# A change to a kernel

A Trainium2 kernel in raw Bass. Each change is traced through the code before it is run; then its result is given, and at the end why.

## The inputs

From the reference program:

~~~python
kernel_name = 'mk_gnn_resnorm_d2_gnn_r16_c14c93'
~~~

The reference program's inputs, by name, type and shape:

~~~text
x: float32 [6250, 16]
src: int32 [200000]
dst: int32 [200000]
edge_attr_16: float32 [200000, 16]
edge_attr_8: float32 [200000, 8]
node_vec1: float32 [6250, 1]
L0_gnn_W_msg_tp: float32 [16, 8, 16]
L0_gnn_W_msg_lin: float32 [16, 16]
L0_gnn_W_upd_tp: float32 [16, 16, 16]
L0_gnn_W_upd_lin: float32 [16, 16]
L1_gnn_W_msg: float32 [16, 256]
L1_gnn_b_msg: float32 [256]
L1_gnn_W_attn: float32 [16, 256]
L1_gnn_b_attn: float32 [256]
~~~

## The kernel

This version passes the check below. Parts that the changes do not touch are left out, as marked.

~~~python
from contextlib import ExitStack
import concourse.bass as bass
from concourse import mybir
F32 = mybir.dt.float32
F16 = mybir.dt.float16
BF16 = mybir.dt.bfloat16
I32 = mybir.dt.int32
ALU = mybir.AluOpType
ACT = mybir.ActivationFunctionType
AX = mybir.AxisListType.X
N = 6250
E = 200000
D = 16
DE = 8
P = 125
CH = E // P
J = 8
NBLK = CH // J
LO = 8
HI = -(-N // LO)
NB = -(-HI // 128)
NG = NB * LO
# ... lines 23 to 31 stand in the diff
TN = N // P
RN = 17
# ... lines 34 to 41 stand in the diff
REST = (N - FULL * 128 * LO) // LO
LAST = N - FULL * 128 * LO - REST * LO
# ... lines 44 to 48 left out
TOTAL_STEP = BLOCK_STEP + TN + 1 + 7
PAY_STEP = TOTAL_STEP + 6
# ... lines 51 to 57 stand in the diff
        def sb(name, shape, dt=F32):
            return ctx.enter_context(nc.sbuf_tensor(name, shape, dt))
        def sem(name):
# ... lines 61 to 67 stand in the diff
        gtab = nc.dram_tensor("gtab", (GP * NT, 4), F32, kind="Internal").ap()
        ident = sb("ident", [128, 128])
        ones = sb("ones", [128, 128])
        iota_i = sb("iota_i", [128, HI + 16], I32)
        iota_hi = sb("iota_hi", [128, HI], F16)
        iota_lo = sb("iota_lo", [128, LO])
        iota_p = sb("iota_p", [128, 3])
# ... lines 75 to 81 left out
        wul = sb("wul", [128, 128])
        w1 = sb("w1", [D + 1, D, 2, D])
        w1p = sb("w1p", [D + 1, 3, 2 * C], BF16)
        w1r = sb("w1r", [D + 1, 2 * C])
# ... lines 86 to 91 stand in the diff
        meta_step = sem("meta_step")
# ... lines 93 to 98 left out
        table_cleared = sem("table_cleared")
# ... lines 100 to 102 left out
        with ExitStack() as st:
            def tsb(name, shape, dt=F32):
                return st.enter_context(nc.sbuf_tensor(name, shape, dt))
# ... lines 106 to 109 left out
            m1 = tsb("m1", [GP, NT, MW], I32)
# ... lines 111 to 116 left out
            iota_n = tsb("iota_n", [128, TN + 1 + NT], I32)
            cnt = tsb("cnt", [P, 2, TN + 1])
            blkf = tsb("blkf", [P, TN + 1])
            blki = tsb("blki", [P, TN + 1], I32)
# ... lines 121 to 127 stand in the diff
            shift = tsb("shift", [128, 128])
            base = tsb("base", [128, 4])
            gt = tsb("gt", [GP, NT, 4])
            fill = tsb("fill", [GP, 4, NT])
# ... lines 132 to 135 left out
            tb = tsb("tb", [GP, NT])
            va = tsb("va", [GP, NT, J], BF16)
# ... lines 138 to 142 left out
            gtab_out = sem("gtab_out")
# ... lines 144 to 149 stand in the diff
            pb = st.enter_context(nc.psum_tensor("pb", [128, 2, 2, CUT], F32))
# ... lines 151 to 154 left out
            def _(sp):
                sp.dma_start(srci[:, :], src.rearrange("(p j) -> p j", p=P)).then_inc(index_in, 16)
                sp.dma_start(dsti[:, :], dst.rearrange("(p j) -> p j", p=P)).then_inc(index_in, 16)
                sp.wait_ge(consts_made, 15)
# ... lines 159 to 165 left out
                sp.dma_start(xa[REST:REST + 1, FULL, 0:LAST, :].rearrange("p l c -> p (l c)"),
                             x[N - LAST:N, :].rearrange("(p l) c -> p (l c)", l=LAST)).then_inc(inputs_in, 16)
# ... lines 168 to 182 left out
                for h in range(2):
                    sp.wait_ge(btab_out[h], 16 * ((NB + 1 - h) // 2))
# ... lines 185 to 190 stand in the diff
                for n in range(3):
                    sp.dma_start(w99[6 * D + n:6 * D + n + 1, :], w1p[D:D + 1, n, :]).then_inc(w99_in, 16)
# ... lines 193 to 204 stand in the diff
                g.memset(tri[:, :], 1.0).then_inc(zero_made, 1)
                g.memset(shift[:, :], 0.0).then_inc(zero_made, 1)
                g.wait_ge(zero_made, 3)
                g.affine_select(out=tri[:, :], in_=tri[:, :], compare_op=ALU.is_gt, fill=0.0, base=0,
                                pattern=[[1, 128]], channel_multiplier=-1).then_inc(consts_made, 1)
                g.affine_select(out=shift[:, :], in_=shift[:, :], compare_op=ALU.not_equal, fill=1.0, base=-1,
                                pattern=[[-1, 128]], channel_multiplier=1).then_inc(consts_made, 1)
                g.affine_select(out=ident[:, :], in_=ident[:, :], compare_op=ALU.not_equal, fill=1.0, base=0,
                                pattern=[[-1, 128]], channel_multiplier=1).then_inc(consts_made, 1)
                g.memset(ones[:, :], 1.0).then_inc(consts_made, 1)
                g.memset(xa[:, :, :, :], 0.0).then_inc(consts_made, 1)
                g.memset(wlin[:, :], 0.0).then_inc(consts_made, 1)
                g.memset(wul[:, :], 0.0).then_inc(consts_made, 1)
                g.memset(w0[:, :], 0.0).then_inc(consts_made, 1)
                g.memset(wu[:, :], 0.0).then_inc(consts_made, 1)
                g.memset(xt[:, :, :], 0.0).then_inc(consts_made, 1)
                g.memset(gt[:, :, :], -1.0).then_inc(consts_made, 1)
                for c in range(SEARCHES):
                    g.wait_ge(g_step, KNOWN_STEP[c] if c < 2 else BLOCK_STEP + (c - 1) * RN)
                    for i in range(RN):
                        n = c * RN + i
                        g.indirect_dma_start(near[:, c % 2, i, :], None, dst.rearrange("(b e) -> b e", e=SBL),
                                             bass.IndirectOffsetOnAxis(ap=blki[:, n:n + 1], axis=0)).then_inc(near_in[c], 16)
                g.wait_ge(g_step, PAY_STEP)
                g.wait_ge(gtab_set, 16)
                for n in range(TN):
                    g.indirect_dma_start(gtab, bass.IndirectOffsetOnAxis(ap=gidx[:, n:n + 1], axis=0), pay[:, n, :], None,
                                         bounds_check=GP * NT - 1, oob_is_err=False).then_inc(gtab_out, 16)
            @block.vector
            def _(v):
# ... lines 235 to 243 left out
                def link(ins):
                    count[0] += 1
                    ins.then_inc(g_step, 1)
                    v.wait_ge(g_step, count[0])
# ... lines 248 to 273 left out
                for n in range(TN + 1):
# ... lines 275 to 277 left out
                    note(v.scalar_tensor_tensor(out=junk[:, n % 2, 0:SBL], in0=near[:, n // RN % 2, n % RN, :], scalar=node[:, n:n + 1],
                                                in1=fone[:, 0:SBL], op0=ALU.is_lt, op1=ALU.mult,
                                                accum_out=cnt[:, 1, n:n + 1]))
# ... lines 281 to 287 stand in the diff
                link(v.tensor_scalar(ngi[:, :], ngi[:, :], 3, None, ALU.logical_shift_right))
                v.memset(junk[:, 0, 0:TN], 0.0)
                link(v.tensor_copy(num, ngi[:, :]))
                link(v.tensor_tensor_scan(run, junk[:, 0, 0:TN], num, 0.0, ALU.add, ALU.add))
# ... lines 292 to 298 left out
                v.tensor_copy(pay[:, :, 2], first[:, 1:])
                link(v.tensor_scalar(pay[:, :, 3], deg, base[0:P, 0:1], None, ALU.add))
                skip = float(GP * NT)
                link(v.tensor_scalar(deg, pay[:, :, 3], -skip, None, ALU.add))
# ... lines 303 to 308 stand in the diff
                v.wait_ge(w_step, 1)
                v.tensor_tensor(w1r[:, :], w1f, w1p[:, 0, :], ALU.subtract).then_inc(w_step, 1)
# ... lines 311 to 313 left out
                v.tensor_tensor(w1r[:, :], w1r[:, :], w1p[:, 1, :], ALU.subtract).then_inc(w_step, 1)
# ... lines 315 to 332 left out
                begin, nd, end, gfirst = (fill[:, i, :] for i in range(4))
                aa, lowest, d1, d2 = (ta[:, i, :] for i in range(4))
                mask = lambda lo, n: m1[:, :, lo:lo + n].bitcast(F32)
# ... lines 336 to 338 left out
                v.tensor_copy(m1[:, :, 0], lowest)
                v.tensor_tensor(d1, aa, lowest, ALU.subtract)
                link(v.tensor_tensor(d2, end, lowest, ALU.subtract))
                slot = iota_lo[:, 0:J].unsqueeze(1).to_broadcast([GP, NT, J])
# ... lines 343 to 365 stand in the diff
            @block.tensor
            def _(pe):
                pe.wait_ge(consts_made, 8)
# ... lines 369 to 371 left out
                pe.wait_ge(consts_made, 15)
# ... lines 373 to 389 left out
                pe.matmul(pg[:, 1, 0:1], tri[0:P, :], ngf[:, 2, TN - 1:TN], start=True, stop=True).then_inc(g_pe, 1)
# ... lines 391 to 397 left out
            def _(act):
                act.wait_ge(index_in, 32)
                act.copy(blk0[:, 3], bj(srci)).then_inc(meta_step, 1)
                act.wait_ge(consts_made, 15)
# ... lines 402 to 411 left out
        with ExitStack() as st:
            def tsb(name, shape, dt=F32):
                return st.enter_context(nc.sbuf_tensor(name, shape, dt))
            mt = tsb("mt", [P, 2, 4, J], I32)
# ... lines 416 to 425 left out
            res = tsb("res", [P, 2, J, D])
            ohl = tsb("ohl", [P, 2, J, LO], BF16)
# ... lines 428 to 435 stand in the diff
            gathered = [sem(f"l0_gathered{h}") for h in range(2)]
# ... lines 437 to 447 left out
            rows_made = sem("rows_made")
# ... lines 449 to 456 left out
            def _(sp):
                def load(k, h):
                    sp.dma_start(mt[:, h, :, :].rearrange("p a j -> p (a j)"),
                                 meta0.rearrange("p b c -> p (b c)")[:, bass.ds(k * 4 * J, 4 * J)]).then_inc(loaded[h], 16)
                    sp.dma_start(e8[:, h, :, :].rearrange("p j c -> p (j c)"),
                                 ea8.rearrange("(p j) c -> p (j c)", p=P)[:, bass.ds(k * J * DE, J * DE)]).then_inc(loaded[h], 16)
                    sp.dma_start(e16[:, h, :, :].rearrange("p j c -> p (j c)"),
                                 ea16.rearrange("(p j) c -> p (j c)", p=P)[:, bass.ds(k * J * D, J * D)]).then_inc(loaded[h], 16)
                def store(k, h):
                    sp.dma_start(etab.rearrange("(p j) c -> p (j c)", p=P)[:, bass.ds(k * J * (D + 1), J * (D + 1))],
                                 joined[:, h, :, :].rearrange("p j c -> p (j c)")).then_inc(join_out[h], 16)
                def next_pair(t):
                    for h in range(2):
                        sp.wait_ge(z_done, 2 * t + h + 1)
                        sp.nop(nofuse=True)
                        sp.wait_ge(hilo_done, 2 * t + h + 1)
                        sp.nop(nofuse=True)
                        sp.wait_ge(join_done, 2 * t + h + 1)
                        sp.nop(nofuse=True)
                        load(2 * t + h + 2, h)
                        store(2 * t + h, h)
# ... lines 478 to 498 stand in the diff
                    g.wait_ge(loaded[h], 48 * (t + 1))
                    if not isinstance(t, int):
                        g.wait_ge(msg_done, k - 1)
                    g.nop(nofuse=True)
# ... lines 503 to 513 stand in the diff
                    for h in range(2):
                        gather(2 * t + h, h, t)
            @block.vector
            def _(v):
                v.memset(zb[:, :], 0.0).then_inc(zeroed, 1)
                v.sem_inc(used, 2)
                def messages(k, h, t):
                    v.wait_ge(gathered[h], 16 * J * (t + 1))
                    z = bg[:, h, :, :].rearrange("p s (j h) -> p s j h", j=DE)
                    v.tensor_tensor(z, z, e8[:, h, :, :].unsqueeze(3).to_broadcast([P, J, DE, D]), ALU.mult).then_inc(z_done, 1)
                    v.wait_ge(z_done, k + 1)
                    v.tensor_copy(hilo[:, h, :, :], mt[:, h, 1:3, :]).then_inc(hilo_done, 1)
                    v.tensor_reduce(msg[:, h, :, :], bg[:, h, :, :].rearrange("p s (j h) -> p s h j", j=DE), AX,
                                    ALU.add).then_inc(msg_done, 1)
                    v.wait_ge(hilo_done, k + 1)
                    v.tensor_tensor(ohl[:, h, :, :], iota_lo[0:P, :].unsqueeze(1).to_broadcast([P, J, LO]),
                                    hilo[:, h, 1, :].unsqueeze(2).to_broadcast([P, J, LO]), ALU.is_equal).then_inc(ohl_done, 1)
                def stationaries(k, h):
                    v.wait_ge(used, k + 1)
                    v.wait_ge(act_done, 2 * k + 2)
                    v.tensor_tensor(res[:, h, :, :], sact[:, h, :, :], s1[:, h, :, :], ALU.subtract).then_inc(res_done, 1)
                    for i in range(J):
                        v.tensor_scalar(ohh[:, h, i, :], iota_hi[0:P, :], hilo[:, h, 0, i:i + 1], None,
                                        ALU.is_equal).then_inc(ohh_done, 1)
                        if i == 0:
                            v.wait_ge(res_done, k + 1)
                            v.tensor_copy(s2[:, h, :, :], res[:, h, :, :]).then_inc(s2_done, 1)
# ... lines 541 to 625 left out
        with ExitStack() as st:
            def tsb(name, shape, dt=F32):
                return st.enter_context(nc.sbuf_tensor(name, shape, dt))
# ... lines 629 to 671 left out
            def _(v):
# ... lines 673 to 698 left out
                base = layer_norm(v, n_step, 2)
                layer_norm_end(v, n_step, base, n_root)
            @block.scalar
            def _(act):
                act.wait_ge(u_done, NG // 2)
                act.activation(us[:, :, :, :], u[:, :, :, :], ACT.Silu, scale=float((D * D) ** -0.5)).then_inc(us_done, 1)
# ... lines 705 to 712 left out
        with ExitStack() as st:
            def tsb(name, shape, dt=F32):
                return st.enter_context(nc.sbuf_tensor(name, shape, dt))
            mt = tsb("mt1", [GP, U, MW], I32)
            edge = tsb("edge", [GP, U, J, D + 1], I32)
            xg = tsb("xg", [GP, 4, J, D])
            res = tsb("res1", [GP, 4, J, D])
            parts = tsb("parts", [GP, 4, J, 128], BF16)
            et = tsb("et", [KS, 2, J, 128], BF16)
            work = tsb("work", [GP, 4, J, D, 2, D])
            state = tsb("state", [GP, U, 3 * C])
            top = tsb("top1", [GP, 7, C])
            gap = tsb("gap", [GP, C])
            corr = tsb("corr", [GP, 4, C])
            carry = tsb("carry", [GP, 2, 2 * C])
            pt = st.enter_context(nc.psum_tensor("pt1", [128, 2, J, 128], BF16))
            pw = st.enter_context(nc.psum_tensor("pw", [128, 4, CUT], F32))
            ps = st.enter_context(nc.psum_tensor("ps", [128, 2, CUT], F32))
# ... lines 731 to 737 stand in the diff
            mid_cut = sem("l1_mid_cut")
# ... lines 739 to 743 left out
            masked = sem("l1_masked")
# ... lines 745 to 752 left out
            st_done = sem("l1_st_done")
# ... lines 754 to 756 left out
            def tile(t, q, off):
                m = q + off
                if isinstance(t, int) and not 0 <= U * t + m < NT:
                    return None
                return U * t + m, m % U, t + m // U
            def channels(t, a=None):
                return t.rearrange("p (i o) -> p i o", i=D) if a is None else t.rearrange("p (i a o) -> p i a o", i=D, a=a)
            def wait(eng, what, value):
                if not isinstance(value, int) or value > 0:
                    eng.wait_ge(what, value)
            def rounds(eng, body, before, after):
                for n in range(-before, U):
                    body(n // U, n % U)
                with eng.Fori(1, NT // U - 1) as t:
                    for q in range(U):
                        body(t, q)
                for n in range(NT - U, NT + after):
                    body(n // U, n % U)
            @block.sync
# ... lines 776 to 806 stand in the diff
                        g.tensor_tensor(parts[:, b % 4, :, 5 * D:6 * D], res[:, b % 4, :, :], parts[:, b % 4, :, 3 * D:4 * D],
                                        ALU.subtract).then_inc(low_cut, 1)
                    if at := tile(t, q, 2):
                        n, b, r = at
                        g.wait_ge(edge_in[b % 4], 16 * (2 * r + b // 4 + 1))
                        wait(g, w_used, 2 + H * (n - 3) if not isinstance(n, int) or n >= 4 else 0)
                        g.nop(nofuse=True)
                        for i in range(J):
                            g.indirect_dma_start(xg[:, b % 4, i, :], None, x1tab,
                                                 bass.IndirectOffsetOnAxis(ap=edge[:, b, i, D:D + 1], axis=0)).then_inc(x_in[b % 4], 16)
                    if at := tile(t, q, 5):
                        n, b, r = at
                        g.wait_ge(meta_in[b], 16 * (r + 1))
# ... lines 820 to 828 stand in the diff
                def body(t, q):
                    now, ahead = tile(t, q, 0), tile(t, q, 1)
                    if now:
                        n, b, r = now
                        act.wait_ge(gap_done, n + 1)
                        act.activation(corr[:, b % 4, :], gap[:, :], ACT.Exp).then_inc(corr_done, 1)
# ... lines 835 to 838 left out
                    if at := tile(t, q, 2):
                        n, b, r = at
                        act.wait_ge(turned, n + 1)
                        wait(act, w_made, J * (n - 1))
                        act.copy(et[:, b % 2, :, :], pt[0:KS, b % 2, :, :]).then_inc(et_copied, 1)
                    if ahead:
                        n, b, r = ahead
                        for i in range(J):
# ... lines 847 to 853 stand in the diff
                        act.copy(parts[:, b % 4, :, 3 * D:5 * D].rearrange("p j (a c) -> p j a c", a=2),
                                 res[:, b % 4, :, :].unsqueeze(2).to_broadcast([GP, J, 2, D])).then_inc(mid_cut, 1)
                    if at := tile(t, q, 4):
                        n, b, r = at
                        act.wait_ge(edge_in[b % 4], 16 * (2 * r + b // 4 + 1))
                        wait(act, turned, n - 3)
                        act.copy(parts[:, b % 4, :, 0:3 * D].rearrange("p j (a c) -> p j a c", a=3),
                                 edge[:, b, :, 0:D].bitcast(F32).unsqueeze(2).to_broadcast([GP, J, 3, D])).then_inc(high_cut, 1)
                    if at := tile(t, q, -1):
                        n, b, r = at
                        act.wait_ge(summed, n + 1)
                        act.copy(state[:, b, C:3 * C], ps[:, b % 2, :]).then_inc(st_done, 1)
                rounds(act, body, 4, 1)
            @block.tensor
            def _(pe):
                pe.wait_ge(primed, 2)
                def body(t, q):
                    def weigh(at, i):
                        n, b, r = at
                        if i % 2 == 0:
                            wait(pe, w_used, H * n + i // 2 + 1)
# ... lines 875 to 916 left out
            def _(v):
                v.sem_inc(w_used, 2)
                v.wait_ge(primed, 2)
                def word(b, i):
                    return mt[:, b, i:i + 1].bitcast(F32)
                def edges(at, i):
                    n, b, r = at
                    v.wait_ge(w_made, J * n + i + 2)
                    v.tensor_tensor(work[:, b % 4, i:i + 2, :, :, :].rearrange("p j i a o -> p (j i) (a o)"),
                                    pw[:, i % 4:i % 4 + 2, :].rearrange("p j (i c) -> p (j i) c", i=D),
                                    xg[:, b % 4, i:i + 2, :].rearrange("p j i -> p (j i)").unsqueeze(2).to_broadcast([GP, 2 * D, 2 * D]),
                                    ALU.mult).then_inc(w_used, 1)
                def maxima(at):
# ... lines 930 to 932 left out
                    v.wait_ge(masked, J * (n + 1))
                    v.tensor_tensor(out(0, 2), s[:, 0:2], s[:, 4:6], ALU.max)
                    v.tensor_tensor(out(2, 4), s[:, 2:4], s[:, 6:8], ALU.max).then_inc(chain, 1)
                    v.wait_ge(chain, MS * n + 1)
# ... lines 937 to 949 stand in the diff
                            s = work[:, b % 4, i:i + 2, :, 0, :]
                            ins = v.tensor_tensor(s, s, channels(state[:, b, 0:C]).unsqueeze(1).to_broadcast([GP, 2, D, D]),
                                                  ALU.subtract)
                        ins.then_inc(less, 1)
                def products(at, half):
                    n, b, r = at
                    v.wait_ge(exped, 2 * n + half + 1)
                    for i in range(half * H, (half + 1) * H, 2):
                        w = work[:, b % 4, i:i + 2, :, :, :]
                        ins = v.tensor_tensor(w[:, :, :, 1, :], w[:, :, :, 1, :], w[:, :, :, 0, :], ALU.mult)
                    ins.then_inc(p_done, 1)
                def carry_on(at):
                    n, b, r = at
                    v.wait_ge(corr_done, n + 1)
                    wait(v, st_done, n)
                    v.tensor_tensor(channels(carry[:, b % 2, :], 2), channels(state[:, (b - 1) % U, C:3 * C], 2),
                                    channels(corr[:, b % 4, :]).unsqueeze(2).to_broadcast([GP, D, 2, D]),
                                    ALU.mult).then_inc(carried, 1)
                def body(t, q):
# ... lines 969 to 981 left out
        with ExitStack() as st:
            def tsb(name, shape, dt=F32):
                return st.enter_context(nc.sbuf_tensor(name, shape, dt))
            ht = tsb("ht", [GP, 2, 3 * C])
# ... lines 986 to 993 left out
            run = tsb("run", [128, 4, 2 * GP])
            rows = tsb("rows", [GP, 2], I32)
            rowf = tsb("rowf", [GP, 4])
            pm = st.enter_context(nc.psum_tensor("pm", [128, 5, 4, 128], F32))
            ht_in = sem("ht_in")
            turned = sem("merge_turned")
            m_beside = sem("merge_m_beside")
            LAST_STEP = 22
            cs_made = sem("merge_cs_made")
# ... lines 1003 to 1009 left out
            def part(s, a, f):
                c = slice(f * 128, (f + 1) * 128)
# ... lines 1012 to 1022 stand in the diff
                    for f in range(4):
# ... lines 1024 to 1038 left out
            def _(v):
                for s in range(2):
# ... lines 1041 to 1052 stand in the diff
                v.wait_ge(turned, 1)
# ... lines 1054 to 1065 left out
                v.tensor_scalar(neg[:, :], neg[:, :], -BIG, None, ALU.mult).then_inc(step, 1)
# ... lines 1067 to 1075 left out
                v.tensor_tensor(wgt[:, :, :], cs[:, 0, :, :, :].rearrange("c f p s -> c f (p s)"), top[:, :, :],
                                ALU.subtract).then_inc(step, 1)
                v.wait_ge(step, 20)
                v.tensor_tensor(dec[:, :, 1:], dec[:, :, 1:], top[:, :, 1:], ALU.subtract).then_inc(step, 1)
                v.wait_ge(exped, 2)
                sums = cs[:, 1, :, :, :].rearrange("c f p s -> c f (p s)")
                v.tensor_tensor(sums, sums, wgt[:, :, :], ALU.mult).then_inc(weighed, 1)
# ... lines 1083 to 1091 left out
            def _(act):
                act.wait_ge(step, 21)
                act.activation(dec[:, :, :], dec[:, :, :], ACT.Exp).then_inc(exped, 1)
# ... lines 1095 to 1104 stand in the diff
            def tsb(name, shape, dt=F32):
                return st.enter_context(nc.sbuf_tensor(name, shape, dt))
            tab = tsb("tab", [128, 3, LO * D, 2, D])
            ft = tsb("ft", [128, NB, LO, D])
            row_in = [sem(f"row_in{b}") for b in range(NB)]
# ... lines 1110 to 1127 stand in the diff
                             y[:, 0:FULL, :, :].rearrange("p b l c -> p b (l c)")).then_inc(out_out, 16)
                sp.dma_start(out[nfull:nfull + REST * LO, :].rearrange("(p l) c -> p (l c)", l=LO),
                             y[0:REST, FULL, :, :].rearrange("p l c -> p (l c)")).then_inc(out_out, 16)
                sp.dma_start(out[N - LAST:N, :].rearrange("(p l) c -> p (l c)", l=LAST),
                             y[REST:REST + 1, FULL, 0:LAST, :].rearrange("p l c -> p (l c)")).then_inc(out_out, 16)
                sp.wait_ge(out_out, 48)
# ... lines 1134 to 1155 stand in the diff
                layer_norm_end(v, n_step, base, n_root)
# ... lines 1157 to 1165 stand in the diff
                act.wait_ge(n_step, 7)
# ... lines 1167 to 1187 left out
~~~

## The check

Each version is built for the chip and then run in the instruction-level simulator with its race detector on. The run must end, and the outputs must be finite and agree with the reference within bounds. A version can fail by a data race, a semaphore race, a deadlock, NaN or inf, wrong values, a read of memory that it has not written, or a refusal by the build. The simulator fills memory that was never written with NaN and refuses most reads of bytes that still belong to an earlier tile. The race detector takes semaphore waits and drains, with what follows from them, as order. Queue order serves between TensorE's matmuls and transposes, except in the row-tile case below; on another engine it does not order a compute instruction's write after an earlier compute instruction's read, whatever the distance. It also counts as data races, when nothing orders them, two engines on one PSUM bank and 32-partition quadrant, reads included; two matmuls from different row tiles of one tiling mode into one bank and quadrant; and two Pool instructions in which different Q7 cores both read or both write the same 16 partitions, the cores being counted from each operand's start partition. A wait on an engine's compute instruction covers its earlier compute instructions. Most reads of SBUF or PSUM bytes last written under another tensor's name are refused, padding included.

## Change 1, to the kernel above

~~~diff
--- before.py
+++ after.py
@@ -23,9 +23,6 @@
 NPAD = NB * 128 * LO
 HIP = NB * 128
 C = D * D
-HEAD, TAIL = NPAD, NPAD + 128
-ROWS = NPAD + 256
-SKIP = ROWS
 BIG = 1.0e38
 SMP = 4
 SBL = CH // SMP
@@ -34,8 +31,11 @@
 GP = 128
 NT = 240
 U = 8
-MW = 12
+MW = 10
 KS = 99
+EMPTY, NEUTRAL = GP * NT, GP * NT + 1
+ROWS = GP * NT + 2
+SKIP = ROWS
 assert GP * NT * J >= E + (J - 1) * N and NT % U == 0
 EPS = 1e-5
 FULL = N // (128 * LO)
@@ -51,7 +51,7 @@
 FILL_STEP = PAY_STEP + 5
 OVER_STEP = FILL_STEP + 2
 KEY_STEP = OVER_STEP + 1 + 4 + 3 + 1 + 2 + 2
-GROUP_STEPS = KEY_STEP + 5
+GROUP_STEPS = KEY_STEP + 6
 def gnn(nc, x, src, dst, ea16, ea8, node_vec1, Wmt, Wml, Wut, Wul, Wm, bm, Wa, ba, out):
     ctx = ExitStack()
     with ctx:
@@ -61,7 +61,9 @@
             return ctx.enter_context(nc.semaphore(name))
         btab = nc.dram_tensor("btab", (NPAD, DE * D), F32, kind="Internal").ap()
         x1tab = nc.dram_tensor("x1tab", (NPAD, D), F32, kind="Internal").ap()
-        rtab = nc.dram_tensor("rtab", (ROWS, 3 * C), F32, kind="Internal").ap()
+        smax = nc.dram_tensor("smax", (ROWS, C), F32, kind="Internal").ap()
+        ssum = nc.dram_tensor("ssum", (ROWS, 2 * C), F32, kind="Internal").ap()
+        lasttab = nc.dram_tensor("lasttab", (NPAD,), I32, kind="Internal").ap()
         meta0 = nc.dram_tensor("meta0", (P, NBLK, 4 * J), I32, kind="Internal").ap()
         etab = nc.dram_tensor("etab", (E, D + 1), I32, kind="Internal").ap()
         meta1 = nc.dram_tensor("meta1", (GP, NT, MW), I32, kind="Internal").ap()
@@ -86,6 +88,8 @@
         w99 = sb("w99", [KS, 2 * C], BF16)
         identb = sb("identb", [128, 128], BF16)
         ends = sb("ends", [GP, 8])
+        hrow = sb("hrow", [GP, 1], I32)
+        lasti = sb("lasti", [128, NB, LO], I32)
         consts_made = sem("consts_made")
         inputs_in = sem("inputs_in")
         index_in = sem("index_in")
@@ -121,7 +125,9 @@
             near = tsb("near", [P, 2, RN, SBL], I32)
             first = tsb("first", [P, TN + 1])
             ngi = tsb("ngi", [P, TN], I32)
-            ngf = tsb("ngf", [P, 4, TN])
+            ngf = tsb("ngf", [P, 6, TN])
+            lasto = tsb("lasto", [P, TN], I32)
+            pado = tsb("pado", [(NPAD - N) // 9, 9], I32)
             pay = tsb("pay", [P, TN, 4])
             gidx = tsb("gidx", [P, TN], I32)
             tri = tsb("tri", [128, 128])
@@ -144,6 +150,9 @@
             gtab_in = sem("gtab_in")
             g_pe = sem("group_pe")
             w_step = sem("w_step")
+            last_step = sem("last_step")
+            last_out = sem("last_out")
+            last_in = sem("last_in")
             w99_in = sem("w99_in")
             bst = tsb("bst", [128, 2, LO, DE * D])
             pt = st.enter_context(nc.psum_tensor("pt", [128, 2, CUT], F32))
@@ -185,6 +194,11 @@
                 sp.wait_ge(gtab_out, 16 * TN)
                 sp.dma_start(gt[:, :, :].rearrange("p t c -> p (t c)"),
                              gtab.rearrange("(p t) c -> p (t c)", p=GP)).then_inc(gtab_in, 16)
+                sp.wait_ge(last_step, 7)
+                sp.dma_start(lasttab[0:N].rearrange("(p t) -> p t", p=P), lasto[:, :]).then_inc(last_out, 16)
+                sp.dma_start(lasttab[N:NPAD].rearrange("(p t) -> p t", t=9), pado[:, :]).then_inc(last_out, 16)
+                sp.wait_ge(last_out, 32)
+                sp.dma_start(lasti[:, :, :], lasttab.rearrange("(b p l) -> p b l", p=128, l=LO)).then_inc(last_in, 16)
                 sp.wait_ge(w_step, 5)
                 for n, part in enumerate((0, 1, 2, 0, 1, 0)):
                     sp.dma_start(w99[n * D:(n + 1) * D, :], w1p[0:D, part, :]).then_inc(w99_in, 16)
@@ -193,12 +207,13 @@
                 sp.wait_ge(g_step, GROUP_STEPS)
                 sp.dma_start(meta1, m1[:, :, :]).then_inc(meta_out, 16)
                 sp.wait_ge(meta_out, 32)
+                sp.wait_ge(last_in, 16)
                 sp.wait_ge(w99_in, 16 * 9)
                 sp.wait_ge(inputs_in, 16 * (5 + 2 * LO + 4))
             @block.gpsimd
             def _(g):
                 g.iota(iota_i[:, 0:HI], [[1, HI]], base=0, channel_multiplier=0).then_inc(consts_made, 1)
-                g.iota(iota_i[:, HI:HI + 1], [[1, 1]], base=HEAD, channel_multiplier=1).then_inc(consts_made, 1)
+                g.iota(iota_i[:, HI:HI + 1], [[1, 1]], base=0, channel_multiplier=NT).then_inc(consts_made, 1)
                 g.iota(iota_n[:, 0:TN + 1], [[1, TN + 1]], base=0, channel_multiplier=TN).then_inc(consts_made, 1)
                 g.iota(iota_n[:, TN + 1:], [[1, NT]], base=0, channel_multiplier=NT).then_inc(consts_made, 1)
                 g.memset(ident[:, :], 0.0).then_inc(zero_made, 1)
@@ -281,7 +296,7 @@
                 v.wait_ge(g_step, count[0])
                 link(v.scalar_tensor_tensor(out=first[:, :], in0=blkf[:, :], scalar=float(SBL), in1=cnt[:, 1, :],
                                             op0=ALU.mult, op1=ALU.add))
-                deg, num, run, has = (ngf[:, i, :] for i in range(4))
+                deg, num, run, has, final, lastg = (ngf[:, i, :] for i in range(6))
                 link(v.tensor_tensor(deg, first[:, 1:], first[:, 0:TN], ALU.subtract))
                 link(v.tensor_scalar(deg, deg, float(J - 1), None, ALU.add))
                 link(v.tensor_copy(ngi[:, :], deg))
@@ -303,6 +318,18 @@
                 link(v.tensor_tensor(deg, deg, has, ALU.mult))
                 link(v.tensor_scalar(gidx[:, :], deg, skip, None, ALU.add))
                 assert count[0] == PAY_STEP
+                v.memset(pado[:, :], EMPTY).then_inc(last_step, 1)
+                v.tensor_scalar(final, first[:, 1:], float(E), None, ALU.is_ge).then_inc(last_step, 1)
+                v.tensor_scalar(lastg, run, base[0:P, 0:1], -1.0, ALU.add, ALU.add).then_inc(last_step, 1)
+                v.wait_ge(last_step, 3)
+                v.scalar_tensor_tensor(out=final, in0=final, scalar=float(GP * NT), in1=lastg, op0=ALU.mult,
+                                       op1=ALU.max).then_inc(last_step, 1)
+                v.wait_ge(last_step, 4)
+                v.tensor_scalar(final, final, float(GP * NT - 1), -float(EMPTY), ALU.min, ALU.add).then_inc(last_step, 1)
+                v.wait_ge(last_step, 5)
+                v.tensor_tensor(final, final, has, ALU.mult).then_inc(last_step, 1)
+                v.wait_ge(last_step, 6)
+                v.tensor_scalar(lasto[:, :], final, float(EMPTY), None, ALU.add).then_inc(last_step, 1)
                 w1f = w1[:, :, :, :].rearrange("k i a o -> k (i a o)")
                 v.wait_ge(inputs_in, 16 * (5 + 2 * LO + 4))
                 v.tensor_copy(w1p[:, 0, :], w1f).then_inc(w_step, 1)
@@ -343,23 +370,23 @@
                 v.tensor_tensor(va[:, :, :], slot, d1.unsqueeze(2).to_broadcast([GP, NT, J]), ALU.is_ge)
                 link(v.tensor_tensor(vb[:, :, :], slot, d2.unsqueeze(2).to_broadcast([GP, NT, J]), ALU.is_lt))
                 link(v.tensor_tensor(va[:, :, :], va[:, :, :], vb[:, :, :], ALU.mult))
-                v.tensor_scalar(mask(3, J), va[:, :, :], 3 * BIG, -3 * BIG, ALU.mult, ALU.add)
+                v.tensor_scalar(mask(2, J), va[:, :, :], 3 * BIG, -3 * BIG, ALU.mult, ALU.add)
                 v.memset(tb[:, 0:1], 1.0)
                 link(v.tensor_tensor(tb[:, 1:NT], nd[:, 1:NT], nd[:, 0:NT - 1], ALU.not_equal))
-                v.tensor_scalar(mask(2, 1)[:, :, 0], tb[:, :], -BIG, None, ALU.mult)
+                v.tensor_scalar(mask(1, 1)[:, :, 0], tb[:, :], -BIG, None, ALU.mult)
                 v.tensor_copy(ends[:, 0:1], nd[:, 0:1])
                 v.tensor_copy(ends[:, 1:2], nd[:, NT - 1:NT])
                 v.tensor_scalar(ends[:, 4:5], nd[:, 0:1], 1.0, None, ALU.add)
-                v.tensor_scalar(ends[:, 3:4], nd[:, 0:1], -1.0, iota_p[:, 0:1], ALU.mult, ALU.add)
-                v.tensor_scalar(iota_p[:, 1:2], iota_p[:, 0:1], 128.0, None, ALU.add)
                 link(v.tensor_scalar(d1, nd, nd[:, 0:1], None, ALU.is_equal))
                 assert count[0] == KEY_STEP
-                link(v.scalar_tensor_tensor(out=d1, in0=d1, scalar=ends[:, 3:4], in1=nd, op0=ALU.mult, op1=ALU.add))
-                link(v.tensor_scalar(d1, d1, -float(SKIP), None, ALU.add))
-                v.tensor_tensor(d2[:, 0:NT - 1], d1[:, 0:NT - 1], tb[:, 1:NT], ALU.mult)
-                link(v.tensor_scalar(d2[:, NT - 1:NT], iota_p[:, 1:2], -float(SKIP), None, ALU.add))
-                v.memset(m1[:, :, MW - 1], 0)
-                link(v.tensor_scalar(m1[:, :, 1], d2, float(SKIP), None, ALU.add))
+                v.tensor_tensor(ends[:, 6:7], ends[:, 0:1], ends[:, 1:2], ALU.is_equal)
+                link(v.tensor_reduce(ends[:, 3:4], d1, AX, ALU.add))
+                link(v.tensor_scalar(ends[:, 3:4], ends[:, 3:4], iota_p[:, 0:1], -1.0, ALU.add, ALU.add))
+                v.tensor_scalar(ends[:, 5:6], ends[:, 3:4], -1.0, float(NEUTRAL), ALU.mult, ALU.add)
+                link(v.tensor_scalar(iota_p[:, 1:2], iota_p[:, 0:1], float(NT - 1), None, ALU.add))
+                link(v.scalar_tensor_tensor(out=ends[:, 5:6], in0=ends[:, 5:6], scalar=ends[:, 6:7], in1=ends[:, 3:4],
+                                            op0=ALU.mult, op1=ALU.add))
+                link(v.tensor_copy(hrow[:, :], ends[:, 5:6]))
                 v.wait_ge(g_pe, 5)
                 link(v.tensor_scalar(ends[:, 2:3], pg[:, 0, 0:1], -1.0, None, ALU.add))
                 assert count[0] == GROUP_STEPS, count[0]
@@ -428,8 +455,7 @@
             stt = tsb("stt", [P, 2, 3, J, LO, D], BF16)
             ohh = tsb("ohh", [P, 2, J, HI], BF16)
             zb = tsb("zb", [P, CUT], BF16)
-            zrow = tsb("zrow", [128, 3 * C])
-            hrow = tsb("hrow", [128, 3 * C])
+            fixed = tsb("fixed", [1, 2, 3 * C])
             ohx = tsb("ohx", [P, 2, J, LO, D], BF16)
             pagg = st.enter_context(nc.psum_tensor("pagg", [128, 2, CUT], F32))
             loaded = [sem(f"l0_loaded{h}") for h in range(2)]
@@ -478,21 +504,17 @@
                 load(0, 0)
                 load(1, 1)
                 sp.wait_ge(rows_made, 4)
-                sp.dma_start(rtab[HEAD:HEAD + 128, :], hrow[:, :]).then_inc(table_cleared, 16)
-                sp.dma_start(rtab[TAIL:TAIL + 128, :], hrow[:, :]).then_inc(table_cleared, 16)
-                per = NPAD // 128
-                view = rtab[0:NPAD, :].rearrange("(p r) c -> p (r c)", p=128)
-                with sp.Fori(0, per) as t:
-                    next_pair(t)
-                    sp.dma_start(view[:, bass.ds(t * 3 * C, 3 * C)], zrow[:, :]).then_inc(table_cleared, 16)
-                with sp.Fori(per, NBLK // 2 - 1) as t:
+                for r in range(2):
+                    sp.dma_start(smax[EMPTY + r:EMPTY + r + 1, :], fixed[:, r, 0:C]).then_inc(table_cleared, 16)
+                    sp.dma_start(ssum[EMPTY + r:EMPTY + r + 1, :], fixed[:, r, C:3 * C]).then_inc(table_cleared, 16)
+                with sp.Fori(0, NBLK // 2 - 1) as t:
                     next_pair(t)
                 for h in range(2):
                     sp.wait_ge(join_done, NBLK - 1 + h)
                     store(NBLK - 2 + h, h)
                 for h in range(2):
                     sp.wait_ge(join_out[h], 16 * (NBLK // 2 + 1))
-                sp.wait_ge(table_cleared, 16 * (per + 2))
+                sp.wait_ge(table_cleared, 64)
             @block.gpsimd
             def _(g):
                 def gather(k, h, t):
@@ -503,11 +525,11 @@
                     for i in range(J):
                         g.indirect_dma_start(bg[:, h, i, :], None, btab,
                                              bass.IndirectOffsetOnAxis(ap=mt[:, h, 0, i:i + 1], axis=0)).then_inc(gathered[h], 16)
-                g.memset(zrow[:, :], 0.0).then_inc(rows_made, 1)
+                g.memset(fixed[:, :, :], 0.0).then_inc(rows_made, 1)
                 g.wait_ge(rows_made, 1)
-                g.memset(zrow[:, C:3 * C].rearrange("p (i a o) -> p i a o", i=D, a=2)[:, :, 0, :], 1.0).then_inc(rows_made, 1)
-                g.memset(hrow[:, 0:C], -BIG).then_inc(rows_made, 1)
-                g.memset(hrow[:, C:3 * C], 0.0).then_inc(rows_made, 1)
+                g.memset(fixed[:, 0, C:3 * C].rearrange("p (i a o) -> p i a o", i=D, a=2)[:, :, 0, :], 1.0).then_inc(rows_made, 1)
+                g.memset(fixed[:, 1, 0:C], -BIG).then_inc(rows_made, 1)
+                g.memset(fixed[:, 0, 0:C], 0.0).then_inc(rows_made, 1)
                 gather(0, 0, 0)
                 gather(1, 1, 0)
                 with g.Fori(1, NBLK // 2) as t:
@@ -731,7 +753,7 @@
             meta_in = [sem(f"l1_meta_in{q}") for q in range(U)]
             edge_in = [sem(f"l1_edge_in{q}") for q in range(4)]
             x_in = [sem(f"l1_x_in{q}") for q in range(4)]
-            scattered = [sem(f"l1_scattered{q}") for q in range(U)]
+            stored = [sem(f"l1_stored{q}") for q in range(U)]
             primed = sem("l1_primed")
             high_cut = sem("l1_high_cut")
             rest_cut = sem("l1_rest_cut")
@@ -776,31 +798,29 @@
             def _(sp):
                 def load(n, q):
                     sp.dma_start(mt[:, q, :], meta1.rearrange("p t c -> p (t c)")[:, bass.ds(n * MW, MW)]).then_inc(meta_in[q], 16)
+                def store(n, q):
+                    sp.wait_ge(st_done, n + 1)
+                    sp.nop(nofuse=True)
+                    sp.dma_start(ssum[0:GP * NT, :].rearrange("(p t) c -> p (t c)", p=GP)[:, bass.ds(n * 2 * C, 2 * C)],
+                                 state[:, q, C:3 * C]).then_inc(stored[q], 16)
+                    sp.dma_start(smax[0:GP * NT, :].rearrange("(p t) c -> p (t c)", p=GP)[:, bass.ds(n * C, C)],
+                                 state[:, q, 0:C]).then_inc(stored[q], 16)
                 for q in range(U):
                     load(q, q)
                 with sp.Fori(0, NT // U - 1) as t:
                     for q in range(U):
-                        sp.wait_ge(scattered[q], 16 * (t + 1))
-                        sp.nop(nofuse=True)
+                        store(U * t + q, q)
                         load(U * t + q + U, q)
+                for q in range(U):
+                    store(NT - U + q, q)
+                for q in range(U):
+                    sp.wait_ge(stored[q], 32 * (NT // U))
             @block.gpsimd
             def _(g):
                 g.memset(state[:, U - 1, :], 0.0).then_inc(primed, 1)
                 g.memset(parts[:, :, :, :], 1.0).then_inc(primed, 1)
                 g.wait_ge(primed, 2)
                 def body(t, q):
-                    if at := tile(t, q, -2):
-                        n, b, r = at
-                        g.wait_ge(st_done, n + 1)
-                        g.nop(nofuse=True)
-                        g.indirect_dma_start(rtab, bass.IndirectOffsetOnAxis(ap=mt[:, b, 1:2], axis=0),
-                                             state[:, b, :], None,
-                                             bounds_check=ROWS - 1, oob_is_err=False).then_inc(scattered[b], 16)
-                    if at := tile(t, q, 3):
-                        n, b, r = at
-                        g.wait_ge(high_cut, n + 1)
-                        g.tensor_tensor(res[:, b % 4, :, :], edge[:, b, :, 0:D].bitcast(F32), parts[:, b % 4, :, 0:D],
-                                        ALU.subtract).then_inc(rest_cut, 1)
                     if at := tile(t, q, 2):
                         n, b, r = at
                         g.wait_ge(mid_cut, n + 1)
@@ -820,9 +840,7 @@
                         g.nop(nofuse=True)
                         g.indirect_dma_start(edge[:, b, :, :].rearrange("p j c -> p (j c)"), None, etab,
                                              bass.IndirectOffsetOnAxis(ap=mt[:, b, 0:1], axis=0)).then_inc(edge_in[b % 4], 16)
-                rounds(g, body, 5, 2)
-                for q in range(U):
-                    g.wait_ge(scattered[q], 16 * (NT // U))
+                rounds(g, body, 5, 0)
             @block.scalar
             def _(act):
                 act.wait_ge(primed, 2)
@@ -847,7 +865,7 @@
                             if i % 2 == 0:
                                 act.wait_ge(w_used, 2 + H * n + i // 2 + 1)
                             s = work[:, b % 4, i, :, 0, :]
-                            act.activation(s, s, ACT.Identity, bias=mt[:, b, 3 + i:4 + i].bitcast(F32)).then_inc(masked, 1)
+                            act.activation(s, s, ACT.Identity, bias=mt[:, b, 2 + i:3 + i].bitcast(F32)).then_inc(masked, 1)
                     if at := tile(t, q, 3):
                         n, b, r = at
                         act.wait_ge(rest_cut, n + 1)
@@ -937,13 +955,13 @@
                     v.tensor_tensor(top[:, 4:6, :], top[:, 0:2, :], top[:, 2:4, :], ALU.max).then_inc(chain, 1)
                     v.wait_ge(chain, MS * n + 2)
                     v.tensor_tensor(top[:, 6, :], top[:, 4, :], top[:, 5, :], ALU.max).then_inc(chain, 1)
-                    wait(v, scattered[b], 16 * r)
+                    wait(v, stored[b], 32 * r)
                     v.wait_ge(chain, MS * n + 3)
-                    v.scalar_tensor_tensor(out=state[:, b, 0:C], in0=state[:, (b - 1) % U, 0:C], scalar=word(b, 2),
+                    v.scalar_tensor_tensor(out=state[:, b, 0:C], in0=state[:, (b - 1) % U, 0:C], scalar=word(b, 1),
                                            in1=top[:, 6, :], op0=ALU.add, op1=ALU.max).then_inc(chain, 1)
                     v.wait_ge(chain, MS * n + 4)
                     wait(v, corr_done, n)
-                    v.scalar_tensor_tensor(out=gap[:, :], in0=state[:, (b - 1) % U, 0:C], scalar=word(b, 2),
+                    v.scalar_tensor_tensor(out=gap[:, :], in0=state[:, (b - 1) % U, 0:C], scalar=word(b, 1),
                                            in1=state[:, b, 0:C], op0=ALU.add, op1=ALU.subtract).then_inc(gap_done, 1)
                     for half in range(2):
                         for i in range(half * H, (half + 1) * H, 2):
@@ -1012,11 +1030,11 @@
                 return both[:, s, c] if a == 0 else ht[:, s, C:3 * C][:, c]
             @block.sync
             def _(sp):
-                sp.dma_start(ht[:, 0, :], rtab[HEAD:HEAD + GP, :]).then_inc(ht_in, 16)
-                sp.dma_start(ht[:, 1, :], rtab[TAIL:TAIL + GP, :]).then_inc(ht_in, 16)
+                sp.dma_start(ht[:, 1, 0:C], smax[0:GP * NT, :].rearrange("(p t) c -> p t c", t=NT)[:, NT - 1, :]).then_inc(ht_in, 16)
+                sp.dma_start(ht[:, 1, C:3 * C], ssum[0:GP * NT, :].rearrange("(p t) c -> p t c", t=NT)[:, NT - 1, :]).then_inc(ht_in, 16)
             @block.tensor
             def _(pe):
-                pe.wait_ge(ht_in, 32)
+                pe.wait_ge(ht_in, 64)
                 pe.wait_ge(m_beside, 2)
                 n = 0
                 for a in range(2):
@@ -1041,12 +1059,13 @@
                     v.tensor_scalar(kd[:, s, :], ident[0:GP, 0:GP], ends[:, s:s + 1], None, ALU.mult).then_inc(step, 1)
                 v.tensor_tensor(rowf[:, 0:1], ends[:, 0:1], ends[:, 1:2], ALU.not_equal).then_inc(step, 1)
                 v.tensor_tensor(rowf[:, 1:2], ends[:, 1:2], ends[:, 2:3], ALU.not_equal).then_inc(step, 1)
-                v.tensor_scalar(rowf[:, 2:4], ends[:, 0:2], -float(SKIP), None, ALU.add).then_inc(step, 1)
+                v.tensor_scalar(rowf[:, 2:3], ends[:, 3:4], -float(SKIP), None, ALU.add)
+                v.tensor_scalar(rowf[:, 3:4], iota_p[:, 1:2], -float(SKIP), None, ALU.add).then_inc(step, 1)
                 v.wait_ge(step, 5)
                 v.tensor_tensor(rowf[:, 0:2], rowf[:, 0:2], rowf[:, 2:4], ALU.mult).then_inc(step, 1)
                 v.wait_ge(step, 6)
                 v.tensor_scalar(rows[:, :], rowf[:, 0:2], float(SKIP), None, ALU.add).then_inc(step, 1)
-                v.wait_ge(ht_in, 32)
+                v.wait_ge(ht_in, 64)
                 for s in range(2):
                     v.tensor_copy(both[:, s, :].rearrange("p (i a o) -> p i a o", i=D, a=2),
                                   ht[:, s, 0:C].rearrange("p (i o) -> p i o", i=D).unsqueeze(2).to_broadcast([GP, D, 2, D])).then_inc(m_beside, 1)
@@ -1095,10 +1114,13 @@
                 act.activation(wgt[:, :, :], wgt[:, :, :], ACT.Exp).then_inc(exped, 1)
             @block.gpsimd
             def _(g):
+                at = bass.IndirectOffsetOnAxis(ap=hrow[:, 0:1], axis=0)
+                g.indirect_dma_start(ht[:, 0, 0:C], None, smax, at).then_inc(ht_in, 16)
+                g.indirect_dma_start(ht[:, 0, C:3 * C], None, ssum, at).then_inc(ht_in, 16)
                 g.wait_ge(ht_made, 2)
                 for s in range(2):
-                    g.indirect_dma_start(rtab, bass.IndirectOffsetOnAxis(ap=rows[:, s:s + 1], axis=0),
-                                         ht[:, s, :], None,
+                    g.indirect_dma_start(ssum, bass.IndirectOffsetOnAxis(ap=rows[:, s:s + 1], axis=0),
+                                         ht[:, s, C:3 * C], None,
                                          bounds_check=ROWS - 1, oob_is_err=False).then_inc(merged, 16)
                 g.wait_ge(merged, 32)
         with ExitStack() as st:
@@ -1110,18 +1132,12 @@
             inv = tsb("inv", [128, 2, LO * D, D])
             logged = sem("logged")
             guessed = sem("guessed")
-            off_by = sem("off_by")
             f_step = sem("f_step")
             n_step = sem("l1_norm_step")
             n_root = sem("l1_norm_root")
             block = st.enter_context(nc.Block())
-            view = rtab[0:NPAD, :].rearrange("(b p l) c -> b p l c", p=128, l=LO)
             @block.sync
             def _(sp):
-                for b in range(NB):
-                    if b >= 3:
-                        sp.wait_ge(f_step, 3 * (b - 2))
-                    sp.dma_start(tab[:, b % 3, :, :, :].rearrange("p (l i) a o -> p l (i a o)", l=LO), view[b, :, :, C:3 * C]).then_inc(row_in[b], 16)
                 sp.wait_ge(n_step, 9)
                 nfull = FULL * 128 * LO
                 sp.dma_start(out[0:nfull, :].rearrange("(b p l) c -> p b (l c)", p=128, l=LO),
@@ -1134,22 +1150,25 @@
             @block.gpsimd
             def _(g):
                 for b in range(NB):
-                    s = tab[:, b % 3, :, 0, :]
-                    g.wait_ge(guessed, b + 1)
-                    g.tensor_tensor(s, s, inv[:, b % 2, :, :], ALU.mult).then_inc(off_by, 1)
+                    if b >= 3:
+                        g.wait_ge(f_step, 4 * (b - 2))
+                    for l in range(LO):
+                        g.indirect_dma_start(tab[:, b % 3, l * D:(l + 1) * D, :, :].rearrange("p i a o -> p (i a o)"), None,
+                                             ssum,
+                                             bass.IndirectOffsetOnAxis(ap=lasti[:, b, l:l + 1], axis=0)).then_inc(row_in[b], 16)
             @block.vector
             def _(v):
                 for b in range(NB):
                     s, t = tab[:, b % 3, :, 0, :], tab[:, b % 3, :, 1, :]
-                    v.wait_ge(row_in[b], 16)
+                    v.wait_ge(row_in[b], 16 * LO)
                     v.wait_ge(guessed, b + 1)
                     v.tensor_tensor(t, t, inv[:, b % 2, :, :], ALU.mult).then_inc(f_step, 1)
-                    v.wait_ge(off_by, b + 1)
-                    v.wait_ge(f_step, 3 * b + 1)
+                    v.tensor_tensor(s, s, inv[:, b % 2, :, :], ALU.mult).then_inc(f_step, 1)
+                    v.wait_ge(f_step, 4 * b + 2)
                     v.scalar_tensor_tensor(out=t, in0=s, scalar=-2.0, in1=t, op0=ALU.add, op1=ALU.mult).then_inc(f_step, 1)
-                    v.wait_ge(f_step, 3 * b + 2)
+                    v.wait_ge(f_step, 4 * b + 3)
                     v.tensor_reduce(ft[:, b, :, :], t.rearrange("p (l i) o -> p l o i", i=D), AX, ALU.add).then_inc(f_step, 1)
-                v.wait_ge(f_step, 3 * NB)
+                v.wait_ge(f_step, 4 * NB)
                 v.tensor_tensor(y[:, :, :, :], y[:, :, :, :], ft[:, :, :, :], ALU.subtract).then_inc(n_step, 1)
                 v.wait_ge(n_step, 1)
                 base = layer_norm(v, n_step, 1)
@@ -1157,9 +1176,9 @@
             @block.scalar
             def _(act):
                 for b in range(NB):
-                    act.wait_ge(row_in[b], 16)
+                    act.wait_ge(row_in[b], 16 * LO)
                     if b >= 2:
-                        act.wait_ge(f_step, 3 * (b - 2) + 2)
+                        act.wait_ge(f_step, 4 * (b - 2) + 3)
                     act.activation(inv[:, b % 2, :, :], tab[:, b % 3, :, 0, :], ACT.Ln).then_inc(logged, 1)
                     act.wait_ge(logged, b + 1)
                     act.activation(inv[:, b % 2, :, :], inv[:, b % 2, :, :], ACT.Exp, scale=-1.0).then_inc(guessed, 1)
~~~

### Trace

1. The diff, in order:
   - Constants: `HEAD/TAIL` go; `MW = 10`, `EMPTY` = 30720, `NEUTRAL` = 30721, `ROWS = SKIP` = 30722; `GROUP_STEPS` becomes `KEY_STEP + 6`.
   - DRAM: `rtab` is split into `smax` and `ssum`, and `lasttab` is added. Resident SBUF gains `hrow` and `lasti`.
   - Setup tiles: `ngf` gets 6 planes, plus `lasto` and `pado`; semaphores `last_step`, `last_out`, `last_in`.
   - Setup SP: DMAs that write `lasttab` and load `lasti`. Setup Pool: the iota at `HI` becomes p*NT.
   - Setup Vector: the `lasto` chain, masks moved one word down in `m1`, and new arithmetic on `ends`, `iota_p`, `hrow`.
   - Layer 0: `zrow` and `hrow` are replaced by `fixed`; four row stores replace the clearing loop.
   - Layer 1: `scattered` becomes `stored`; SP gains `store`; Pool loses its scatter block and its `tile(t, q, 3)` block; Pool's trailing rounds drop to 0; ACT and Vector word indices shift.
   - Merge: head rows gathered through `hrow`, tail rows loaded with a stride, `ht_in` waited at 64.
   - Final: gathers through `lasti`; `off_by` goes, and its multiply moves to Vector with `f_step` at 4 per block.

2. Shapes in setup. HI = ceil(6250/8) = 782, NB = 7, NPAD = 7168. NPAD - N = 918 = 102 * 9, so `pado` is [102, 9] and `lasttab[N:NPAD]` fits it. TN = 50 and 125 * 50 = 6250 fits `lasto`. `lasti` [128, 7, 8] matches `(b p l) -> p b l`. SP waits `last_out` 32 before reading `lasttab` back and `last_in` 16 before the block ends, which orders the read after both writes.

3. Does the `last_step` chain count to 7? `pado` gives 1, `final` 2, `lastg` 3, max 4, min 5, multiply 6, `lasto` 7. Each dependent operation waits for the preceding count, and SP waits for 7. The values: a node with edges gets its final group index, clamped to 30719, minus 30720, times `has`, plus 30720; a node without edges gets `EMPTY`. The counts and the addresses close.

4. Does `GROUP_STEPS` match? After `KEY_STEP` the links are: reduce, `ends[:, 3:4]`, `iota_p[:, 1:2]`, the `scalar_tensor_tensor`, the `hrow` copy, and `ends[:, 2:3]`. That is six. The unlinked writes of `ends[:, 6:7]` and `ends[:, 5:6]` precede linked Vector instructions whose waits cover earlier ones. When begin and end nodes are equal, `hrow` is (NEUTRAL - e3) + e3 = 30721, inside `ROWS`. In `m1`, words 0, 1 and 2 to 9 fill all 10, and readers use `word(b, 1)` and `mt[:, b, 2 + i:3 + i]`.

5. Layer 0: `fixed` is [1, 2, 768] fp32, 6144 bytes per partition, the same as the two removed 3072-byte tiles. The first memset gives `rows_made` 1 and is waited for; the other three write disjoint ranges, all starting at partition 0. SP waits for 4. The four stores give 64 on `table_cleared`, matching its wait. Nothing remains open here.

6. Layer 1, Pool. The removed text holds two blocks. The first is the scatter, whose job moves to SP's `store`. The second is:
   `g.wait_ge(high_cut, n + 1)` and `g.tensor_tensor(res[:, b % 4, :, :], edge[:, b, :, 0:D].bitcast(F32), parts[:, b % 4, :, 0:D], ALU.subtract).then_inc(rest_cut, 1)`.
   Is this producer added again elsewhere? The plus lines of the whole diff contain no `rest_cut` and no write of the layer 1 `res` tile at this stage. The hunk header agrees: 31 old lines, 29 new, with 17 kept, 14 removed and 12 added, so those five lines are really gone. The elided lines are untouched by the diff.

7. Who still depends on it? ACT keeps, under `tile(t, q, 3)`, the line `act.wait_ge(rest_cut, n + 1)`, then copies `res` into `parts[:, b % 4, :, 3 * D:5 * D]` and increments `mid_cut`. Could an unseen producer exist? In the passing code one increment per tile came from Pool and ACT waited n + 1, exactly one per tile, so the removed line accounts for the full count.

8. The first trips by hand. `rounds(act, body, 4, 1)` begins at n = -4, that is `body(-1, 4)`. Offset 4 gives m = 8, hence tile 0: ACT waits `edge_in[0]` ≥ 16 and makes `high_cut` 1. Pool's trip n = -5 (`body(-1, 3)`, offset 5) had gathered that edge. Next, n = -3 is `body(-1, 5)`: offset 3 gives m = 8, tile 0, and ACT waits `rest_cut` ≥ 1. Its value is 0 and no printed instruction raises it. ACT is stuck before any `mid_cut`.

9. Pool at n = -2, `body(-1, 6)`, offset 2 gives tile 0 and `g.wait_ge(mid_cut, 1)`. That is raised only after ACT's blocked wait, so Pool stops as well and the x gathers for tile 0 never issue. SP's `store(0, 0)` waits `st_done` ≥ 1, which ACT raises at offset -1, later still. Vector and TensorE wait on products of these. A middle trip or a last trip is never reached. The unwritten `res` would otherwise be read, but ACT's wait stands in front of that read.

10. Remaining places, briefly. `stored[q]` rises 32 per use and Vector waits 32 * r before rewriting slot b; the last SP wait is 32 * 30. In the merge, four DMAs give `ht_in` 64. In the final block eight gathers per b give 16 * LO, and `f_step` runs 4 per block with matching waits.

11. Weighing. Setup and layer 0 show nothing that fails before layer 1. The missing increment of `rest_cut` is certain on every schedule and is met at the first software-pipeline trips of layer 1. The forecast is a hang: ACT waits on `rest_cut`, Pool on `mid_cut`, SP on `st_done`.

Verdict before the run: it deadlocks (chance of passing: 3 in 100).

### Result

The version deadlocked.

~~~text
DeadlockException: Deadlock detected!
simulate(): machine quiescent with 34 timeline(s) still parked — deadlock:
  core 0 I-1948: parked on SemWait { wait: SyncWait { sync_type: semaphore, id: 204, ant_name: Some("l1_st_done"), wait_mode: sem_ge_reg, wait_value: None, wait_reg: Some("SP_tmp_1945") }, receive_overhead_ns: 0 }
  core 0 I-2190: parked on SemWait { wait: SyncWait { sync_type: semaphore, id: 189, ant_name: Some("l1_mid_cut"), wait_mode: sem_ge_imm, wait_value: Some(1), wait_reg: None }, receive_overhead_ns: 35 }
  core 0 I-3079: parked on SemWait { wait: SyncWait { sync_type: semaphore, id: 188, ant_name: Some("l1_rest_cut"), wait_mode: sem_ge_imm, wait_value: Some(1), wait_reg: None }, receive_overhead_ns: 8 }
[cut]
~~~

## Trying a fix

Step 6 found the removed producer, and steps 8 and 9 the chain: I-3079 is ACT at `l1_rest_cut` 1, I-2190 Pool at `l1_mid_cut` 1, I-1948 SP at `l1_st_done` (message cut). The repair must restore Pool's subtraction and its `rest_cut` increment before the `mid_cut` wait.

~~~diff
--- before.py
+++ after.py
@@ -822,4 +822,9 @@
                 g.wait_ge(primed, 2)
                 def body(t, q):
+                    if at := tile(t, q, 3):
+                        n, b, r = at
+                        g.wait_ge(high_cut, n + 1)
+                        g.tensor_tensor(res[:, b % 4, :, :], edge[:, b, :, 0:D].bitcast(F32), parts[:, b % 4, :, 0:D],
+                                        ALU.subtract).then_inc(rest_cut, 1)
                     if at := tile(t, q, 2):
                         n, b, r = at
~~~

The block again writes `res` and gives one `rest_cut` per tile, at offset 3, after ACT's `high_cut` from offset 4 and before Pool's `mid_cut` wait at offset 2. No space is added, and zero trailing Pool rounds suffice for positive offsets. The risk is a fault behind the hang, in the new stores, merge or final gathers; their printed counts close, and `edge` reuse is ordered through `st_done`, the meta load and `meta_in`. Chance of passing: 86 in 100.

The patched version stopped with an error in the simulator.

~~~text
RuntimeError: Attempt to update semaphore #205 ht_in in software dma but it must start at 0 and instead its value is 16
~~~

### A second try, on top of the first

The `rest_cut` hang is gone: layer 1 finished, and a second fault that it hid now shows in the merge. The message says that `ht_in` (semaphore 205) must be 0 when a software DMA first updates it, but holds 16. Change 1 put four DMAs on it: two tail loads from SP, which are hardware-generated, and two head gathers from Pool, which are software-generated. One SP load landed first and left 16. The line that set it off is `g.indirect_dma_start(ht[:, 0, 0:C], None, smax, at).then_inc(ht_in, 16)`. The repair must give Pool's gathers a semaphore of their own, and TensorE and Vector must wait for 32 on each. Making Pool wait would not bring the value back to 0. At the other printed Pool DMAs, `near_in`, `gtab_out`, `gathered`, `row_in`, `edge_in`, `x_in` and `merged` take only Pool increments.

~~~diff
--- before.py
+++ after.py
@@ -1020,4 +1020,5 @@
             pm = st.enter_context(nc.psum_tensor("pm", [128, 5, 4, 128], F32))
             ht_in = sem("ht_in")
+            head_in = sem("head_in")
             turned = sem("merge_turned")
             m_beside = sem("merge_m_beside")
@@ -1040,5 +1041,6 @@
             @block.tensor
             def _(pe):
-                pe.wait_ge(ht_in, 64)
+                pe.wait_ge(ht_in, 32)
+                pe.wait_ge(head_in, 32)
                 pe.wait_ge(m_beside, 2)
                 n = 0
@@ -1071,5 +1073,6 @@
                 v.wait_ge(step, 6)
                 v.tensor_scalar(rows[:, :], rowf[:, 0:2], float(SKIP), None, ALU.add).then_inc(step, 1)
-                v.wait_ge(ht_in, 64)
+                v.wait_ge(ht_in, 32)
+                v.wait_ge(head_in, 32)
                 for s in range(2):
                     v.tensor_copy(both[:, s, :].rearrange("p (i a o) -> p i a o", i=D, a=2),
@@ -1121,6 +1124,6 @@
             def _(g):
                 at = bass.IndirectOffsetOnAxis(ap=hrow[:, 0:1], axis=0)
-                g.indirect_dma_start(ht[:, 0, 0:C], None, smax, at).then_inc(ht_in, 16)
-                g.indirect_dma_start(ht[:, 0, C:3 * C], None, ssum, at).then_inc(ht_in, 16)
+                g.indirect_dma_start(ht[:, 0, 0:C], None, smax, at).then_inc(head_in, 16)
+                g.indirect_dma_start(ht[:, 0, C:3 * C], None, ssum, at).then_inc(head_in, 16)
                 g.wait_ge(ht_made, 2)
                 for s in range(2):
~~~

`head_in` starts at 0 and only Pool's two gathers raise it, to 32; `ht_in` reaches 32 from the two SP loads. Both consumers wait for both totals, so the order before reading `ht` is the same as with 64. One more semaphore is needed in this scope, and the limit is likely not reached. What remains open is the part not yet run: merge rows, `hrow` values and the final gathers, whose printed counts and indices close. Chance of passing: 87 in 100.

The patched version passed the check.

Both faults are cured. The run confirms the restored `rest_cut` producer together with separate `ht_in` and `head_in` counts; the patched version was not run on a chip. The pass also settles the second try's open guess on the semaphore limit. Only Pool's subtraction returns from the removed text; its scatter stays in SP's `store`.

## Why change 1 failed

Two rules decide the case. From the code, a wait whose only increment is deleted can never be met; before the change, Pool's subtraction supplied that increment once per tile, and also the data that ACT copies.

From the second message, a semaphore must stand at 0 when a software DMA first updates it. Before the change, the head and tail rows both came from SP loads, so no Pool DMA touched that semaphore. The change kept the total right but mixed both kinds of DMA on one count.

A chip would hang on the first fault as well: the Trainium skill's page on debugging hangs names unsatisfiable semaphore waits as a cause. For the second, the Trainium skill's page on DMA asks for one dedicated semaphore that is 0 at first DMA use; what a chip does with the mixed count was not tried.

The trace in hindsight. The forecast was right, and for the real cause. Step 6 decided it: it split the removed text into two blocks and found that only the scatter had a successor. Its hunk count holds on recount (31 - 14 + 12 = 29). Steps 7 to 9 hold too; the trip numbers -5, -4, -3 and -2 recompute for tile 0.

Step 9's remark that Vector and TensorE wait on these products rests partly on left-out lines.

Step 10 counted `ht_in` to 64 correctly but did not ask which kind of DMA raised it, and so passed over the second fault. The first try's forecast named the merge as a risk, yet leaned on the same closed counts. The patched version's pass bears out the counts in step 10 for `stored`, `row_in` and `f_step`.

To carry over. When a change moves one engine's job elsewhere and deletes adjacent blocks, list every semaphore that the deleted lines raised and look for a surviving increment for each wait that remains. Where a DMA moves to another engine, check also that its semaphore stands at 0 when a software DMA of Pool first updates it. One that SP's or ACT's DMAs also raise may already hold a count by then; a right total does not show this.
